# A change to a kernel

A Trainium2 kernel in raw Bass. Each change is traced through the code before it is run; then its result is given, and at the end why.

## The inputs

From the reference program:

~~~python
kernel_name = 'mk_flamingo_gated_d2_seqx_r4_f7f0a2'
~~~

The reference program's inputs, by name, type and shape:

~~~text
x: float32 [8, 256, 256]
ctx_1024: float32 [8, 120, 256]
mask_Bx1x1xS2_ff0: float32 [8, 1, 1, 120]
g_xattn: float32 [2]
g_ffn: float32 [2]
L0_xattn_Wq: float32 [256, 256]
L0_xattn_bq: float32 [256]
L0_xattn_Wk: float32 [256, 256]
L0_xattn_bk: float32 [256]
L0_xattn_Wv: float32 [256, 256]
L0_xattn_bv: float32 [256]
L0_xattn_Wo: float32 [256, 256]
L0_xattn_bo: float32 [256]
L0_ffn_router_w: float32 [256, 8]
L0_ffn_w_gate: float32 [8, 256, 688]
L0_ffn_w_up: float32 [8, 256, 688]
L0_ffn_w_down: float32 [8, 688, 256]
L1_xattn_Wq: float32 [256, 256]
L1_xattn_bq: float32 [256]
L1_xattn_Wk: float32 [256, 256]
L1_xattn_bk: float32 [256]
L1_xattn_Wv: float32 [256, 256]
L1_xattn_bv: float32 [256]
L1_xattn_Wo: float32 [256, 256]
L1_xattn_bo: float32 [256]
L1_ffn_router_w: float32 [8, 256]
L1_ffn_w1_all: float32 [8, 256, 256]
L1_ffn_w2_all: float32 [8, 256, 256]
~~~

## The kernel

This version passes the check below. Parts that the changes do not touch are left out, as marked.

~~~python
from contextlib import ExitStack
import concourse.bass as bass
from concourse import mybir
F32 = mybir.dt.float32
BF16 = mybir.dt.bfloat16
I32 = mybir.dt.int32
U32 = mybir.dt.uint32
ALU = mybir.AluOpType
ACT = mybir.ActivationFunctionType
X = mybir.AxisListType.X
P = 128
NEG = -1000000000.0
def need(eng, sem, value):
    if not isinstance(value, int) or value > 0:
        eng.wait_ge(sem, value)
def apart(eng, passed, *waits):
    for sem, v in waits:
        need(eng, sem, v)
    if any(not isinstance(v, int) for _, v in waits):
        eng.sem_inc(passed, 1)
def flamingo_kernel(nc, x, ctx_rows, mask, g_xattn, g_ffn, attn_w, attn_b, router_w, experts, out):
    NB, S, D = x.shape
# ... lines 23 to 26 left out
    KT = D // P
    NT = NB * S // P
    QT = S // P
    NU = NT
    Q4 = 32
    NE = router_w[0].shape[1]
    TOPK = 2
# ... lines 34 to 36 left out
    EARLY = 5
    N1 = -(-(EARLY * NT * P // NB * TOPK - NE * (P - 1)) // P)
    BLOCKS = (ROWS + NE * (P - 1)) // P
    NSEG = 2 * NE + 1
    REGION = NT * P + P
    DX = D + 2
# ... lines 43 to 45 left out
    assert QT == 2 and KT == 2 and N1 < BLOCKS
    xs_dram = nc.dram_tensor("xs_dram", [NE * REGION + P, DX], F32, kind="Internal").ap()
    ys_dram = nc.dram_tensor("ys_dram", [ROWS + BLOCKS * P, D], F32, kind="Internal").ap()
    es = ExitStack()
    with es:
# ... lines 51 to 100 left out
        zrow = q_flat[:, 2 * KT * 2 * S - DX:2 * KT * 2 * S]
# ... lines 102 to 119 left out
        full_j = share[:, 2240:2240 + N1 * NE].rearrange("p (j e) -> p j e", e=NE)
        full_n, full_at, full_u = (share[:, 2400 + n * NE:2400 + (n + 1) * NE] for n in range(3))
        full_x, full_t = (share[:, 2432 + n * N1:2432 + (n + 1) * N1] for n in range(2))
# ... lines 123 to 125 left out
        rest_cmp = q_flat[:, 432:432 + (BLOCKS - N1) * NSEG]
# ... lines 127 to 129 left out
        rest_j, rest_x, rest_k = (q_flat[:, 960 + n * 32:960 + n * 32 + BLOCKS - N1] for n in range(3))
# ... lines 131 to 152 left out
        pad_i = sb("pad_i", [P, NE], I32)
# ... lines 154 to 171 left out
        jrow = sb("jrow", [P, N1])
        jrow_x = sb("jrow_x", [P, N1])
        rest_no = sb("rest_no", [P, BLOCKS - N1])
        lower = sb("lower", [P, 2 * NE, 2 * NE])
        mhalf = sb("mhalf", [P, QT])
        ps = es.enter_context(nc.psum_tensor("ps", [P, 8, 512], F32))
# ... lines 178 to 192 left out
        D_pad = sem("pads_scattered")
# ... lines 194 to 231 left out
        d_pad = sem("pad_rows_ready")
# ... lines 233 to 241 left out
        g_z = sem("zeros_ready")
# ... lines 243 to 255 left out
        def x2_psum(G):
            if G % NU == NU - 1:
                return ps[:, 5, KT * P:2 * KT * P] if G < NU else ps[:, 2, 0:KT * P]
            return ps[:, 6, 0:KT * P]
        LAST_LOGITS = ((7, 6, 3), (5, 5, 5))
        def rank_psum(B, n):
            return ps[:, 3, n * NE:(n + 1) * NE]
        FILL_V = {0: 2, 1: 3, 4: 4, 5: 5, 6: 6, 7: 7}
        def at(u):
            return u // 2, u % 2 == 0, u // 2 + 1 < NB
        def run_blocks(l, step):
            for j in range(BLOCKS):
                step(j, j % U3, j == 0, j == BLOCKS - 1)
        J0 = (0, BLOCKS)
        def uses(l, j):
            return j // U3 + BLOCKS // U3 * l
        def scattered(B):
            return D_sc[B % NB], 64 * (B // NB + 1)
        UP = [[(0, 0, 344), (1, HID[0], 344), (2, 344, 344), (3, HID[0] + 344, 344)], [(0, 0, HID[1])]]
        REST = (HID[0] - P) // (KD[0] - 1)
        DOWN = [[(0, 0, P)] + [(c, P + (c - 1) * REST, REST) for c in range(1, KD[0])],
                [(c, c * P, P) for c in range(KD[1])]]
        assert DOWN[0][-1][1] + REST == HID[0] and REST < P
        def load_expert(eng, l, e):
            loaded = L_last if l == 0 and e == NE - 1 else L_exp
            slot = w_all[:, bass.ds(e * EW[l], EW[l])]
            ups, down = experts[l][:-1], experts[l][-1]
            dst = slot[:, 0:KT * UPW[l]].rearrange("p (k n) -> p k n", k=KT)
            for i, w in enumerate(ups):
                eng.dma_start(dst[:, :, i * HID[l]:(i + 1) * HID[l]],
                              w[bass.ds(e, 1), :, :].rearrange("e (k p) n -> p (e k) n", p=P)).then_inc(loaded, 16)
            dst = slot[:, KT * UPW[l]:EW[l]].rearrange("p (c n) -> p c n", c=KD[l])
            if l == 0:
                eng.dma_start(dst[:, 0, :], down[bass.ds(e, 1), 0:P, :].rearrange("e p n -> p (e n)")).then_inc(loaded, 16)
                eng.dma_start(dst[0:REST, 1:KD[0], :],
# ... lines 291 to 296 stand in the diff
            def load_att(l, i, s):
                sp.dma_start(w_att[:, i, :, :], attn_w[l][i].rearrange("(k p) n -> p k n", p=P)).then_inc(s, 16)
            def load_wo(l):
                for m in range(2):
                    sp.dma_start(w_att[64 * m:64 * m + 64, 3, :, :],
                                 attn_w[l][3][P * m:P * m + P, :].rearrange("(h r) n -> r h n", h=2)).then_inc(L_wo, 16)
            def load_ctx(h):
                sp.dma_start(ctx_sb[0:K, 4 * h:4 * h + 4, :],
                             ctx_rows[4 * h:4 * h + 4, :, :].rearrange("b k d -> k b d")).then_inc(L_ctx[h], 16)
            load_ctx(0)
            sp.dma_start(x_sb[:, 0:2, :], xv[:, 0:2, :]).then_inc(L_x[0], 16)
            load_att(0, 1, L_wk)
            load_att(0, 0, L_wq)
            load_att(0, 2, L_wv)
            q_b, k_b, v_b, o_b = attn_b[0]
            sp.dma_start(bv[:, :], v_b.unsqueeze(0).to_broadcast([P, D])).then_inc(L_vr, 16)
            sp.dma_start(x_sb[:, 2:4, :], xv[:, 2:4, :]).then_inc(L_x[1], 16)
            load_ctx(1)
            load_wo(0)
            sp.dma_start(bo[:, :], o_b.unsqueeze(0).to_broadcast([P, D])).then_inc(L_gates, 16)
            sp.dma_start(wr[:, 0, :, :], router_w[0].rearrange("(k p) n -> p k n", p=P)).then_inc(L_vr, 16)
            for i, (a, z) in enumerate(((4, 8), (8, 16))):
                sp.dma_start(x_sb[:, a:z, :], xv[:, a:z, :]).then_inc(L_x[i + 2], 16)
            q_b, k_b, v_b, o_b = attn_b[1]
            sp.dma_start(bq[:, 1, :], q_b).then_inc(L_small1, 16)
            sp.dma_start(bk[:, 1, :], k_b).then_inc(L_small1, 16)
            sp.dma_start(wr[:, 1, :, :], router_w[1].rearrange("(k p) n -> p k n", p=P)).then_inc(L_small1, 16)
            for l in range(2):
                for e in range(NE - 1 if l == 0 else NE):
                    sp.wait_ge(p_o, NU * l + min(1 + 2 * e, NU - 3))
                    if l == 0 and e == NE - 2:
                        sp.wait_ge(p_k, 4)
                        sp.wait_ge(p_v, NB)
                    load_expert(sp, l, e)
                def load_block(j):
                    J, u = J0[l] + j, j % U3
                    if j >= U3:
                        sp.wait_ge(b_x, J - U3 + 1)
                        sp.wait_ge(d_xid, J - U3 + 1)
                    row = sp.value_load(xrow_i[0:1, j:j + 1], min_val=0, max_val=NE * REGION)
                    sp.dma_start(xg[:, u, :], xs_dram[bass.ds(row, P), :]).then_inc(L_xg[u], 16)
                sp.wait_ge(d_l1, 14 * (l + 1))
                for b in range(EARLY):
                    sp.wait_ge(*scattered(NB * l + b))
                sp.wait_ge(p_q, 2 * NB * (l + 1))
                for j in range(2):
                    load_block(j)
                if l == 0:
                    sp.wait_ge(p_pv[1], NU)
                    load_expert(sp, 0, NE - 1)
                sp.wait_ge(d_c, NU * (l + 1))
                for j in range(2, N1 - 5):
# ... lines 349 to 359 stand in the diff
                    load_att(1, 1, L_wk)
                    load_att(1, 0, L_wq)
                    load_att(1, 2, L_wv)
                    load_wo(1)
                    sp.dma_start(bv[:, :], v_b.unsqueeze(0).to_broadcast([P, D])).then_inc(L_b1, 16)
                    sp.dma_start(bo[:, :], o_b.unsqueeze(0).to_broadcast([P, D])).then_inc(L_b1, 16)
                sp.wait_ge(D_pad, 16 * (NE * (l + 1) + 1))
                for b in range(EARLY, NB):
                    sp.wait_ge(*scattered(NB * l + b))
                sp.wait_ge(d_l2, 19 * (l + 1))
                if l == 0:
                    load_ctx(0)
                    load_ctx(1)
                for j in range(N1, BLOCKS):
                    load_block(j)
                for u in range(U3):
                    sp.wait_ge(D_y[u], 16 * BLOCKS // U3 * (l + 1))
                for b in range(NB):
                    sp.dma_start(yg[:, b, :, :, :].rearrange("p t k d -> p t (k d)"),
                                 ys_dram[b * QT * P * TOPK:(b + 1) * QT * P * TOPK, :].rearrange(
                                     "(t p k) d -> p t (k d)", t=QT, k=TOPK)).then_inc(D_gl[b], 16)
            ov = out.rearrange("b (t p) d -> p b t d", p=P)
            for b in range(NB):
                sp.wait_ge(d_comb, NT + 2 * (b + 1))
                sp.dma_start(ov[:, b, :, :], x_sb[:, 2 * b:2 * b + 2, :]).then_inc(D_out[b % 2], 16)
            sp.wait_ge(D_out[0], 16 * NB // 2)
            sp.wait_ge(D_out[1], 16 * NB // 2)
        @block.gpsimd
        def _(g):
            g.memset(ident[:], 0.0).then_inc(C_id, 1)
            g.memset(hmask[:], 1.0).then_inc(C_g, 1)
            g.memset(mhalf[:], -0.5).then_inc(C_g, 1)
            g.memset(sel[:], 0.0).then_inc(C_g, 1)
            g.wait_ge(C_id, 1)
            g.affine_select(out=ident[:], in_=ident[:], compare_op=ALU.not_equal, fill=1.0, base=0,
# ... lines 395 to 414 left out
            def late_consts():
# ... lines 416 to 423 left out
                ramp(eR[:], NE, REGION, 0, 0).then_inc(C_g, 1)
                ramp(thr[:], NT, P, P, 0).then_inc(C_g, 1)
                ramp(jrow[:], N1, 1, 0, 0).then_inc(C_g, 1)
                ramp(jrow_x[:], N1, P, -REGION, 0).then_inc(C_g, 1)
                ramp(tokid[:], NT, TOPK * P, 0, TOPK).then_inc(C_g, 1)
                ramp(spare[:], BLOCKS, P, ROWS, 1).then_inc(C_g, 1)
                ramp(rest_no[:], BLOCKS - N1, 1, 0, 0).then_inc(C_g, 1)
                g.memset(seg_row[:, 2 * NE:NSEG], float(NE * REGION)).then_inc(C_g, 1)
                g.memset(seg_off[:, 0:1], 0.0).then_inc(C_g, 1)
                g.wait_ge(C_g, 27)
            def part_consts():
                g.tensor_copy(ident_b[:], ident[:]).then_inc(C_sel, 1)
                g.tensor_copy(sel_sum[:], sel[:]).then_inc(C_sum, 1)
                for n in range(4):
                    for part in range(1, 3):
                        g.wait_ge(C_sum, 2 * n + part)
                        g.affine_select(out=sel_sum[:], in_=sel_sum[:], compare_op=ALU.not_equal, fill=-1.0,
                                        base=-Q4 * n - 4 * part, pattern=[[-1, 4]], channel_multiplier=1).then_inc(C_sum, 1)
# ... lines 442 to 462 left out
            def scatter_rows(B, t, k):
                s = (NU * (B // NB) + 2 * (B % NB)) % 6
                g.indirect_dma_start(xs_dram, bass.IndirectOffsetOnAxis(ap=slot_now[:, B % 2, t, k:k + 1], axis=0),
# ... lines 466 to 478 left out
            def store_block(l, j):
# ... lines 480 to 482 left out
                g.indirect_dma_start(ys_dram, bass.IndirectOffsetOnAxis(ap=dest_i[:, u:u + 1], axis=0),
                                     y_sb[:, u, :], None).then_inc(D_y[u], 16)
            for l in range(2):
# ... lines 486 to 507 left out
                g.memset(zrow, 0.0).then_inc(g_z, 1)
                g.wait_ge(g_z, 2 * l + 1)
                g.memset(zrow[:, D:D + 1], 1000000.0).then_inc(g_z, 1)
# ... lines 511 to 530 left out
        def _(a):
# ... lines 532 to 542 left out
            for l in range(2):
# ... lines 544 to 610 left out
                    a.wait_ge(L_gates, 48)
                    a.activation(tg[:, :], gates[:, :], ACT.Tanh).then_inc(C_a, 1)
                    xnT_evac(B0 + 1, 6)
                    ctx_evac(1)
                else:
                    ctx_evac(0)
                    ctx_evac(1)
                    for h in range(2):
                        for m in range(KT):
                            k_evac(h, m)
                    ln1_apply(B0)
                    xnT_evac(B0, 2)
                    q_evac(B0, (3, 1))
                    ln1_apply(B0 + 1)
                    xnT_evac(B0 + 1, 6)
                max_evac(G0)
                if l == 0:
                    a.wait_ge(C_v, 2)
                for u in range(NU):
                    b, even, nxt = at(u)
                    B, G = B0 + b, G0 + u
                    if not even and b + 2 < NB:
                        ln1_apply(B + 2)
                    exp(G, 0)
                    exp(G, 1)
                    if u + 1 < NU:
                        max_evac(G + 1)
                    if even and nxt:
                        q_evac(B + 1, (2, 3))
                    if l == 0 and u in (2, 3):
                        k_evac(1, u - 2)
                    if not even and b + 2 < NB:
                        xnT_evac(B + 2, 2)
                    if u >= 2:
                        x2_evac(G - 2)
# ... lines 646 to 651 stand in the diff
                def blk0(j, u, first, last):
                    for q in range(2):
                        a.wait_ge(b_up, 4 * j + 2 * q + 1)
                        need(a, e_h, 2 * j - 1 + q)
                        a.activation(act_sb[:, 344 * q:344 * q + 344], ps[:, 2 * q, 0:344], ACT.Silu).then_inc(e_act, 1)
                    if j < 2:
                        x2_evac(G1 - 1 + j)
                    a.wait_ge(b_hT, 2 * j + 1)
                    need(a, b_y, j)
# ... lines 661 to 666 stand in the diff
                    a.wait_ge(b_hT, 2 * BLOCKS + j + 1)
                    need(a, b_y, BLOCKS + j - 1)
                    a.copy(hT[:, KD[1] * (j % 2):KD[1] * (j % 2) + KD[1], :],
                           ps[:, 4, 0:HID[1]].rearrange("p (c n) -> p c n", c=KD[1])).then_inc(e_hT, 1)
                def y_evac(j):
                    a.wait_ge(b_y, BLOCKS + j + 1)
                    a.wait_ge(D_y[j % U3], 16 * uses(1, j))
                    if j == 0:
                        a.wait_ge(d_c, 2 * NU)
                    a.copy(y_sb[:, j % U3, :], ps[:, 6, 0:D]).then_inc(e_y, 1)
                def blk1(j, u, first, last):
                    a.wait_ge(b_up, 4 * BLOCKS + j + 1)
                    a.wait_ge(e_h, 2 * BLOCKS + j - 1)
                    a.activation(act_pair[:, j % 2, :], ps[:, j % 2, 0:HID[1]], ACT.Relu).then_inc(e_act, 1)
                    if j >= 1:
                        hT_evac(j - 1)
                    if j >= 2:
                        y_evac(j - 2)
                    if j == 0:
                        x2_evac(G1 - 1)
                    if j == 1:
# ... lines 688 to 693 stand in the diff
                        hT_evac(j)
                        y_evac(j - 1)
                        y_evac(j)
                run_blocks(l, (blk0, blk1)[l])
        @block.vector
        def _(v):
            v.memset(mask_f, 0.0).then_inc(C_mf, 1)
            v.memset(cumb[:], 0.0)
            def first_consts():
                v.wait_ge(C_g, 9)
                v.tensor_reduce(emask[:, :], hmask[:, :].rearrange("p (g e) -> p e g", e=2), X, ALU.add).then_inc(C_e, 1)
                v.tensor_reduce(mk[:, 0:1], sel[:, 0:3], X, ALU.add).then_inc(C_e, 1)
                v.tensor_reduce(mk[:, 1:2], sel[:, 1:3], X, ALU.add).then_inc(C_e, 1)
                v.wait_ge(C_e, 1)
                v.tensor_scalar(qs[:, :], emask[:, :], 0.25, None, ALU.mult).then_inc(C_qs, 1)
                v.wait_ge(C_qs, 1)
            def query_bias(l):
                v.wait_ge(*((L_qk, 32) if l == 0 else (L_small1, 48)))
                v.tensor_tensor(bq4[:, l, :, :], bq[:, l, :].unsqueeze(2).to_broadcast([P, KT, 2]),
                                qs[:, :].unsqueeze(1).to_broadcast([P, KT, 2]), ALU.mult).then_inc(C_q, 1)
            def split_mask(piece):
                a, z = ((0, 2), (2, 4), (4, NB))[piece]
                part_f, part_hi, at_ = mask_f[:, a:z, :], mask_hi[:, a:z, :], 6 * piece
                if piece == 0:
                    v.wait_ge(L_mask, 64)
                    v.wait_ge(C_e, 3)
                v.tensor_scalar(part_f, part_f, mk[:, 0:1], -NEG, ALU.mult, ALU.mult).then_inc(d_m, 1)
                v.wait_ge(d_m, at_ + 1)
                for part in range(1, 3):
                    v.tensor_copy(part_hi, part_f).then_inc(d_m, 1)
                    v.wait_ge(d_m, at_ + 2 * part)
                    v.scalar_tensor_tensor(out=part_f, in0=part_hi, scalar=mk[:, 1:2] if part == 1 else sel[:, 2:3], in1=part_f,
                                           op0=ALU.mult, op1=ALU.add).then_inc(d_m, 1)
                    v.wait_ge(d_m, at_ + 2 * part + 1)
                v.tensor_copy(mask3[:, a:z, :], part_f).then_inc(d_m, 1)
            def split_bias(l):
                v.tensor_scalar(bo[:, :], bo[:, :], mk[:, 0:1], -0.25, ALU.mult, ALU.mult).then_inc(d_bo, 1)
                v.wait_ge(d_bo, 5 * l + 1)
                for part in range(1, 3):
                    v.tensor_copy(bo_rows[:, :], bo[:, :]).then_inc(d_bo, 1)
                    v.wait_ge(d_bo, 5 * l + 2 * part)
                    v.scalar_tensor_tensor(out=bo[:, :], in0=bo_rows[:, :], scalar=mk[:, 1:2] if part == 1 else sel[:, 2:3],
                                           in1=bo[:, :], op0=ALU.mult, op1=ALU.add).then_inc(d_bo, 1)
                    v.wait_ge(d_bo, 5 * l + 2 * part + 1)
                v.tensor_copy(bo_rows[:, :], bo[:, :]).then_inc(C_bo, 1)
            for l in range(2):
# ... lines 740 to 777 left out
                def divide(G):
                    for h in range(2):
                        v.wait_ge(p_pv[h], G + 1)
                    v.transpose(ctx_q[:, 0:4 * P], ps[:, 4, :]).then_inc(d_ct, 1)
                    v.wait_ge(d_ct, G + 1)
                    v.reciprocal(recT[:, :, :], ctx_q[:, DH:4 * P - DH].rearrange("p (e r) -> p e r", e=2)[:, :, 0:7 * Q4 + 1:Q4]
                                 ).then_inc(d_rec, 1)
                    v.wait_ge(d_rec, G + 1)
                    v.tensor_tensor(ctx_n.rearrange("p (n e d) -> p e n d", n=8, e=2),
                                    ctx_q[:, :].rearrange("p (e r) -> p e r", e=2)[:, :, 0:8 * Q4].rearrange(
                                        "p e (n c) -> p e n c", n=8)[:, :, :, 0:DH],
                                    recT[:, :, :].unsqueeze(3).to_broadcast([P, 2, 8, DH]), ALU.mult).then_inc(d_cn, 1)
                    v.wait_ge(d_cn, G + 1)
                    need(v, p_o, G - 1)
                    v.transpose(cT[:, G % 2, :, :].rearrange("p k q -> p (k q)"), ctx_n).then_inc(d_c, 1)
# ... lines 793 to 829 left out
                def route2(B):
                    b = B % NB
                    v.wait_ge(p_rk, B + 1)
                    if b == EARLY - 1 or b == NB - 1:
                        v.tensor_copy((cnt_early if b < NB - 1 else cnt)[:, :], rank_psum(B, 2)).then_inc(d_cnt, 1)
                    v.tensor_tensor(rk[:, :, :], ps[:, 3, 0:2 * NE].rearrange("p (t e) -> p t e", t=2),
                                    eR[:, :].unsqueeze(1).to_broadcast([P, 2, NE]), ALU.add).then_inc(d_rk, 1)
                    v.wait_ge(d_rk, B + 1)
                    v.tensor_tensor(prod[:, :, :, :], onehot[:, :, :, :],
                                    rk[:, :, :].unsqueeze(2).to_broadcast([P, 2, TOPK, NE]), ALU.mult).then_inc(d_r2, 1)
                    v.tensor_tensor(cumb[:, :], cumb[:, :], maskb[:, 0, :], ALU.add).then_inc(d_cum, 1)
                    v.wait_ge(d_r2, 2 * B + 1)
                    v.tensor_reduce(slotf[:, :, :], prod[:, :, :, :], X, ALU.add).then_inc(d_r2, 1)
                    v.wait_ge(d_cum, 2 * B + 1)
                    v.tensor_tensor(cumb[:, :], cumb[:, :], maskb[:, 1, :], ALU.add).then_inc(d_cum, 1)
                    v.wait_ge(d_r2, 2 * B + 2)
                    if B >= 2:
                        v.wait_ge(*scattered(B - 2))
                    v.tensor_copy(slot_now[:, B % 2, :, :], slotf[:, :, :]).then_inc(d_slot, 1)
                def list_full(part):
                    F = 14 * l
                    if part == 0:
# ... lines 852 to 862 left out
                        v.tensor_tensor(full_j, jrow[:, :].unsqueeze(2).to_broadcast([P, N1, NE]),
                                        full_at.unsqueeze(1).to_broadcast([P, N1, NE]), ALU.is_ge).then_inc(d_l1, 1)
                        v.tensor_scalar(full_u, full_at, -1.0, float(N1), ALU.mult, ALU.add).then_inc(d_l1, 1)
                        v.wait_ge(d_l1, F + 5)
                        v.tensor_reduce(be[:, 0:N1], full_j, X, ALU.add).then_inc(d_l1, 1)
                        v.wait_ge(d_l1, F + 6)
                        v.scalar_tensor_tensor(out=used[:, :], in0=full_u, scalar=0.0, in1=full_n, op0=ALU.max, op1=ALU.min).then_inc(d_l1, 1)
                    if part == 1:
                        v.wait_ge(d_l1, F + 7)
                        v.tensor_tensor(full_j, full_j, full_at.unsqueeze(1).to_broadcast([P, N1, NE]), ALU.mult).then_inc(d_l1, 1)
# ... lines 873 to 881 left out
                        v.scalar_tensor_tensor(out=xrow_i[:, 0:N1], in0=be[:, 0:N1], scalar=float(REGION), in1=full_t,
                                               op0=ALU.mult, op1=ALU.add).then_inc(d_l1, 1)
                        v.tensor_scalar(woff_i[:, 0:N1], be[:, 0:N1], float(EW[l]), None, ALU.mult).then_inc(d_l1, 1)
                def x_evac(j):
                    J, u = J0[l] + j, j % U3
                    v.wait_ge(b_x, J + 1)
                    if j == 0:
                        v.wait_ge(d_l1, 14 * (l + 1))
                    need(v, d_dest, J - U3 + 1)
                    v.scalar_tensor_tensor(out=xid[:, u:u + 1], in0=xg[:, u, D + 1:D + 2], scalar=be[:, j:j + 1],
                                           in1=xg[:, u, D:D + 1], op0=ALU.not_equal, op1=ALU.add).then_inc(d_xid, 1)
                    need(v, b_up, 4 * j if l == 0 else 4 * BLOCKS + j)
                    v.tensor_copy(xgT[:, :, :], ps[:, 2 if j == 0 else 7, 0:KT * P].rearrange("p (k n) -> p k n", k=KT)).then_inc(e_x, 1)
# ... lines 895 to 897 left out
                    first_consts()
                    query_bias(0)
                    split_mask(0)
                    ln1_stats(B0 + 1)
                    values(B0, 6)
                else:
                    query_bias(1)
                    v.wait_ge(L_b1, 32)
                    split_bias(1)
                    combine(0, 0)
                    v.wait_ge(d_comb, 2)
                    ln1_stats(B0)
                    for b in range(4):
                        values(B0 + b, BANK_V[b % 3])
                    combine(0, 1)
                    v.wait_ge(d_comb, 4)
                    ln1_stats(B0 + 1)
                    for b in range(4, 6):
                        values(B0 + b, BANK_V[b % 3])
                row_max(G0, 0)
                row_max(G0, 1)
                split_max(G0)
                if l == 0:
                    v.wait_ge(L_mcol, 16)
                    v.tensor_scalar(mask_col[0:K, :], mask_col[0:K, :], NEG, None, ALU.mult).then_inc(C_v, 2)
                    values(B0 + 1, 4)
                else:
                    values(B0 + 6, 4)
                    values(B0 + 7, 5)
                for u in range(NU):
                    b, even, nxt = at(u)
                    B, G = B0 + b, G0 + u
                    if u + 1 < NU:
                        row_max(G + 1, 0)
                        row_max(G + 1, 1)
# ... lines 933 to 938 stand in the diff
                        route2(B - 2)
                    if even and b + 2 < NB:
                        if l == 1:
                            combine(0, b + 2)
                            v.wait_ge(d_comb, 2 * (b + 2) + 2)
                        ln1_stats(B + 2)
                    if even and b >= 2:
                        route1(B - 2)
                    if l == 0 and u == 0:
                        v.wait_ge(C_a, 1)
# ... lines 949 to 962 stand in the diff
                    if part == 0:
                        v.wait_ge(d_cnt, 2 * l + 2)
                        v.tensor_tensor(rest_e, cnt[:, :].unsqueeze(2).to_broadcast([P, NE, NT]),
                                        thr[:, :].unsqueeze(1).to_broadcast([P, NE, NT]), ALU.is_ge).then_inc(d_l2, 1)
                    if part == 1:
                        v.wait_ge(d_l2, F + 1)
                        v.tensor_reduce(rest_n, rest_e, X, ALU.add).then_inc(d_l2, 1)
                        v.wait_ge(d_l2, F + 2)
                        v.scalar_tensor_tensor(out=rest_over, in0=rest_n, scalar=-float(P), in1=cnt[:, :],
                                               op0=ALU.mult, op1=ALU.add).then_inc(d_l2, 1)
                    if part == 2:
                        v.wait_ge(d_l1, 14 * (l + 1))
                        v.tensor_tensor(rest_len[:, 0:NE], rest_n, used[:, :], ALU.subtract).then_inc(d_l2, 1)
                        v.scalar_tensor_tensor(out=seg_row[:, NE:2 * NE], in0=rest_n, scalar=float(P), in1=eR[:, :],
                                               op0=ALU.mult, op1=ALU.add).then_inc(d_l2, 1)
                        v.wait_ge(d_l2, F + 3)
                        v.tensor_scalar(rest_len[:, NE:2 * NE], rest_over, 0.0, None, ALU.is_gt).then_inc(d_l2, 1)
                    if part == 3:
                        v.wait_ge(d_l2, F + 6)
                        v.tensor_tensor(rest_c, lower[:, :, :], rest_len.unsqueeze(1).to_broadcast([P, 2 * NE, 2 * NE]),
                                        ALU.mult).then_inc(d_l2, 1)
                        v.wait_ge(d_l2, F + 7)
                        v.tensor_reduce(rest_at[:, 0:2 * NE], rest_c, X, ALU.add).then_inc(d_l2, 1)
                    if part == 4:
                        v.wait_ge(d_l2, F + 8)
                        v.tensor_tensor(rest_at[:, 2 * NE:NSEG], rest_at[:, 2 * NE - 1:2 * NE], rest_len[:, 2 * NE - 1:2 * NE],
                                        ALU.add).then_inc(d_l2, 1)
                        v.wait_ge(d_l2, F + 9)
                        v.tensor_scalar(rest_j, rest_no[:, :], rest_at[:, 2 * NE:NSEG], None, ALU.min).then_inc(d_l2, 1)
                        v.scalar_tensor_tensor(out=seg_off[:, 1:NSEG + 1], in0=rest_at, scalar=-float(P), in1=seg_row[:, :],
                                               op0=ALU.mult, op1=ALU.add).then_inc(d_l2, 1)
                    if part == 5:
                        v.wait_ge(d_l2, F + 10)
                        v.tensor_tensor(cmp, rest_j.unsqueeze(2).to_broadcast([P, n2, NSEG]),
                                        rest_at.unsqueeze(1).to_broadcast([P, n2, NSEG]), ALU.is_ge).then_inc(d_l2, 1)
                        v.wait_ge(d_l2, F + 11)
                        v.tensor_tensor(rest_d, seg_off[:, 1:NSEG + 1], seg_off[:, 0:NSEG], ALU.subtract).then_inc(d_l2, 1)
                    if part == 6:
# ... lines 1001 to 1003 left out
                        v.scalar_tensor_tensor(out=be[:, N1:BLOCKS], in0=cmp[:, :, NE], scalar=-float(NE), in1=rest_k,
                                               op0=ALU.mult, op1=ALU.add).then_inc(d_l2, 1)
                    if part == 7:
                        v.wait_ge(d_l2, F + 15)
                        v.tensor_tensor(cmp, cmp, rest_d.unsqueeze(1).to_broadcast([P, n2, NSEG]), ALU.mult).then_inc(d_l2, 1)
                    if part == 8:
# ... lines 1010 to 1012 left out
                        v.scalar_tensor_tensor(out=xrow_i[:, N1:BLOCKS], in0=rest_j, scalar=float(P), in1=rest_x,
                                               op0=ALU.mult, op1=ALU.add).then_inc(d_l2, 1)
                        v.tensor_scalar(woff_i[:, N1:BLOCKS], be[:, N1:BLOCKS], float(NE), float(EW[l]),
# ... lines 1016 to 1027 left out
                    v.scalar_tensor_tensor(out=zsum[:, :], in0=zsum[:, :], scalar=1e-6 if l == 0 else 0.0, in1=wcomb[:, :, 0],
                                           op0=ALU.mult, op1=ALU.add).then_inc(C_v, 1)
                    v.wait_ge(C_v, 2 + 6 * l + 3)
                    v.reciprocal(zsum[:, :], zsum[:, :]).then_inc(C_v, 1)
                    v.wait_ge(C_v, 2 + 6 * l + 4)
                    v.tensor_scalar(zsum[:, :], zsum[:, :], tg[:, 2 + l:3 + l], None, ALU.mult).then_inc(C_v, 1)
                    v.wait_ge(C_v, 2 + 6 * l + 5)
                    v.tensor_tensor(wcomb[:, :, :], top8[:, :, 0:TOPK], zsum[:, :].unsqueeze(2).to_broadcast([P, NT, TOPK]),
                                    ALU.mult).then_inc(C_v, 1)
                    v.wait_ge(C_v, 2 + 6 * l + 6)
                def block_rows(j):
                    J, u = J0[l] + j, j % U3
                    v.wait_ge(d_xid, J + 1)
                    need(v, D_y[u], 16 * uses(l, j))
                    v.tensor_tensor(dest_i[:, u:u + 1], xid[:, u:u + 1], spare[:, j:j + 1], ALU.min).then_inc(d_dest, 1)
                def y_evac(j):
                    block_rows(j)
                    v.wait_ge(b_y, j + 1)
                    if j == 0:
                        v.wait_ge(d_c, NU)
                    v.tensor_copy(y_sb[:, j % U3, :], ps[:, 6, 0:D]).then_inc(e_y, 1)
                G1, B1 = G0 + NU - 1, B0 + NB - 1
                def counts_done():
                    v.wait_ge(d_cnt, 2 * l + 2)
                    v.tensor_tensor(pad_i[:, :], cnt[:, :], eR[:, :], ALU.add).then_inc(d_pad, 1)
                    v.wait_ge(d_cum, 2 * NB * (l + 1))
                    v.memset(cumb[:], 0.0)
                def beside0(j):
                    if j == 0:
                        route2(B1 - 1)
                        logits_copy(G1 - 1, LAST_LOGITS[l][1])
                    if j == 1:
                        logits_copy(G1, LAST_LOGITS[l][2])
                        route1(B1)
                        top_shift()
# ... lines 1063 to 1079 stand in the diff
                    if j == 4:
                        route2(B1)
                        counts_done()
                    if j == 5:
                        top_shift()
                    if 5 <= j <= 7:
                        for part in range(3):
                            list_rest(3 * (j - 5) + part)
                    if j == 8:
                        top_weights()
                def blk0(j, u, first, last):
                    if first:
                        logits_copy(G1 - 2, LAST_LOGITS[l][0])
                        route1(B1 - 1)
                    for q in range(2):
                        v.wait_ge(e_act, 2 * j + q + 1)
                        v.wait_ge(b_up, 4 * j + 2 * q + 2)
                        need(v, b_hT, 2 * j)
                        v.tensor_tensor(h_sb[:, 344 * q:344 * q + 344], act_sb[:, 344 * q:344 * q + 344],
                                        ps[:, 2 * q + 1, 0:344], ALU.mult).then_inc(e_h, 1)
                    if first:
                        residual(G1)
                    if not last:
                        if j + 1 == N1:
                            v.wait_ge(d_l2, 19)
                        x_evac(j + 1)
                    if not first:
                        y_evac(j - 1)
                    v.wait_ge(b_hT, 2 * j + 2)
                    need(v, b_y, j)
                    v.tensor_copy(hT[:, 4, :], ps[:, 5, 0:P])
                    v.tensor_copy(hT[0:REST, 5, :], ps[0:REST, 5, P:2 * P]).then_inc(e_hTv, 1)
                    if last:
                        y_evac(j)
                    beside0(j)
                def blk1(j, u, first, last):
                    if j >= 2:
                        block_rows(j - 2)
                    if not last:
                        if j + 1 == N1:
                            v.wait_ge(d_l2, 38)
                        x_evac(j + 1)
# ... lines 1122 to 1134 left out
        def _(t):
            t.wait_ge(C_id, 2)
            for l in range(2):
# ... lines 1138 to 1252 left out
                def idle_products(n, bank):
                    for _ in range(n):
                        t.matmul(ps[:, bank, 0:4 * K], ident_b[:, :], sel_rows[:, :, :].rearrange("p j k -> p (j k)"),
                                 start=True, stop=True)
# ... lines 1257 to 1317 left out
                for u in range(NU):
# ... lines 1319 to 1332 left out
                    if u == NU - 1:
                        idle_products(8, 7)
                    elif l == 1 and even and u >= 2:
                        idle_products(2, 7)
# ... lines 1337 to 1339 left out
                        t.wait_ge(a_x2, G - 2)
                    if l == 0 and u == 0:
                        t.wait_ge(a_ctx, 4)
                        t.wait_ge(d_v, 2)
                    if l == 1 and u == 0:
                        t.wait_ge(d_v, 2 * NB)
                    if l == 0 and u - 1 in FILL_V:
                        t.wait_ge(d_v, FILL_V[u - 1] + 1)
                    if l == 0 and u - 1 in (2, 3):
                        t.wait_ge(a_k, u)
                    shifted(G)
                    if u + 1 < NU:
                        t.wait_ge(d_max[0], G + 2)
                    if u >= 3:
                        route(G - 3, 1)
                    if u == 1:
                        t.wait_ge(L_wo, 32 * (l + 1))
                        t.wait_ge(C_bo, l + 1)
                    if u >= 1:
                        out_proj(G - 1)
                    if u + 1 < NU:
                        t.wait_ge(d_max[1], G + 2)
                    if even and nxt:
                        q_proj(B + 1, 0, 2)
                    if not even and b + 2 < NB:
                        x_t(B + 2, 2)
                    if not even and b >= 2:
                        ranks(B - 2)
                    if u + 1 < NU:
                        max_t(G + 1)
                    values(G, 0)
                    if even and nxt:
                        q_proj(B + 1, 1, 3)
                    values(G, 1)
# ... lines 1374 to 1382 stand in the diff
                        k_proj(1, u - 2)
                G1, B1 = G0 + NU - 1, B0 + NB - 1
                t.wait_ge(d_o, G1)
                t.wait_ge(d_lg, G1 - 2)
                t.wait_ge(d_rk, B1 - 1)
                t.wait_ge(L_exp, 16 * (4 * (NE - 1) if l == 0 else 4 * (NE - 1) + 2 * NE))
                OTHERS = -(-(EARLY * NT * P // NB * (TOPK - 1) - (NE - 1) * (P - 1)) // P)
                def last_ranks(B):
                    t.wait_ge(d_rk, B)
                    ranks(B)
                def up(j, off):
                    t.wait_ge(e_x, J0[l] + j + 1)
                    for n, (bank, col, w) in enumerate(UP[l]):
                        if l == 0:
                            need(t, e_h, 2 * j - 1 + n // 2) if n % 2 else need(t, e_act, 2 * j - 1 + n // 2)
                        else:
                            t.wait_ge(e_act, 2 * BLOCKS + j - 1)
                            bank = j % 2
                        if l == 0 and n == 3 and j in (1, 3):
                            t.wait_ge(d_rk, B1 + j // 2)
                        if l == 0 and n == 3 and j == 2:
                            t.wait_ge(d_lg, G1 + 1)
                        for k in range(KT):
                            i = t.matmul(ps[:, bank, 0:w], xgT[:, k, :], w_all[:, bass.ds(off + (k * UPW[l] + col - EW[l]), w)],
                                         start=(k == 0), stop=(k == KT - 1))
                        i.then_inc(b_up, 1)
                def h_t0(j):
                    t.wait_ge(e_h, 2 * j + 2)
                    if j == 0:
                        t.wait_ge(d_ct, NU)
                    need(t, e_hT, j)
                    for c, at_, _ in DOWN[0]:
                        if c == 4:
                            i.then_inc(b_hT, 1)
                            need(t, e_hTv, j)
# ... lines 1418 to 1432 left out
                def down(j, off):
# ... lines 1434 to 1439 left out
                    for c, _, r in DOWN[l]:
                        i = t.matmul(ps[:, 6, 0:D], hT[0:r, c + KD[1] * (j % 2) * l, :],
                                     w_all[0:r, bass.ds(off + (KT * UPW[l] + c * D - EW[l]), D)],
                                     start=(c == 0), stop=(c == KD[l] - 1))
                    i.then_inc(b_y, 1)
                def weights(j):
                    if j == N1:
                        t.wait_ge(d_l2, 19 * (l + 1))
                    return t.value_load(woff_i[0:1, j:j + 1], min_val=EW[l], max_val=NE * EW[l])
                offs = {}
                def blk0(j, u, first, last):
# ... lines 1451 to 1455 left out
                    if j == 1:
                        last_ranks(B1 - 1)
                        route(G1 - 1, LAST_LOGITS[l][1])
                    if j == 2:
                        route(G1, LAST_LOGITS[l][2])
                    if j == 3:
                        last_ranks(B1)
                    up(j, offs[j])
                    if j == 0:
                        x2_t(G1 - 1)
                        out_proj(G1)
                        t.wait_ge(d_lg, G1 - 1)
                    if j == 1:
                        t.wait_ge(e_hTv, 1)
                        x2_t(G1)
                    if not last:
                        block_t(j + 1)
                    if not first:
                        down(j - 1, offs[j - 1])
                    if last:
                        h_t0(j)
                        down(j, offs[j])
                def blk1(j, u, first, last):
                    offs[j] = weights(j)
                    up(j, offs[j])
                    if j == 0:
                        x2_t(G1 - 1)
                    if j == 2:
                        t.wait_ge(d_o, G1 + 1)
                        x2_t(G1)
                    if not last:
                        block_t(j + 1)
                    if j == 0:
                        out_proj(G1)
                    if j >= 1:
                        h_t1(j - 1)
# ... lines 1492 to 1500 stand in the diff
                    if j == 4:
                        last_ranks(B1)
                    if last:
                        h_t1(j)
                        down(j - 1, offs[j - 1])
                        down(j, offs[j])
                run_blocks(l, (blk0, blk1)[l])
def kernel(**inputs):
    import numpy as np
    import concourse.bacc as bacc
    from concourse.bass_utils import run_bass_kernel_spmd
    nc = bacc.Bacc("TRN2", target_bir_lowering=False, num_devices=1)
    arrays = {}
    def dram(name, a):
        a = np.ascontiguousarray(a)
        arrays[name] = a
        return nc.dram_tensor(name, a.shape, mybir.dt.from_np(a.dtype), kind="ExternalInput").ap()
    I = {k: np.asarray(v) for k, v in inputs.items()}
    attn_w, attn_b, router_w, experts = [], [], [], []
    for l in range(2):
        ws = [I[f"L{l}_xattn_W{c}"] for c in "qkvo"]
        attn_w.append([dram(f"w{c}{l}", w.T if l else w) for c, w in zip("qkvo", ws)])
        bs = [I[f"L{l}_xattn_b{c}"] for c in "qkvo"]
        attn_b.append([dram(f"b{c}{l}", b.reshape(2, 128).T if c in "qk" else b) for c, b in zip("qkvo", bs)])
    router_w = [dram("router0", I["L0_ffn_router_w"]), dram("router1", I["L1_ffn_router_w"].T)]
    experts = [[dram("gate0", I["L0_ffn_w_gate"]), dram("up0", I["L0_ffn_w_up"]), dram("down0", I["L0_ffn_w_down"])],
               [dram("w1", I["L1_ffn_w1_all"]), dram("w2", I["L1_ffn_w2_all"])]]
    x = dram("x", I["x"])
    ctx_rows = dram("ctx", I["ctx_1024"])
    mask = dram("mask", I["mask_Bx1x1xS2_ff0"].reshape(8, 120))
    out = nc.dram_tensor("out", x.shape, F32, kind="ExternalOutput").ap()
    flamingo_kernel(nc, x, ctx_rows, mask, dram("g_xattn", I["g_xattn"]), dram("g_ffn", I["g_ffn"]),
                    attn_w, attn_b, router_w, experts, out)
    r = run_bass_kernel_spmd(nc, [arrays], core_ids=[0])
    return r.results[0]["out"]
~~~

## The check

Each version is built for the chip and then run in the instruction-level simulator with its race detector on. The run must end, and the outputs must be finite and agree with the reference within bounds. A version can fail by a data race, a semaphore race, a deadlock, NaN or inf, wrong values, a read of memory that it has not written, or a refusal by the build. The simulator fills memory that was never written with NaN and refuses most reads of bytes that still belong to an earlier tile. The race detector takes semaphore waits and drains, with what follows from them, as order. Queue order serves between TensorE's matmuls and transposes, except in the row-tile case below; on another engine it does not order a compute instruction's write after an earlier compute instruction's read, whatever the distance. It also counts as data races, when nothing orders them, two engines on one PSUM bank and 32-partition quadrant, reads included; two matmuls from different row tiles of one tiling mode into one bank and quadrant; and two Pool instructions in which different Q7 cores both read or both write the same 16 partitions, the cores being counted from each operand's start partition. A wait on an engine's compute instruction covers its earlier compute instructions. Most reads of SBUF or PSUM bytes last written under another tensor's name are refused, padding included.

## Change 1, to the kernel above

~~~diff
--- before.py
+++ after.py
@@ -291,6 +291,9 @@
                               down[bass.ds(e, 1), P:HID[0], :].rearrange("e (c p) n -> p (e c) n", p=REST)).then_inc(loaded, 16)
             else:
                 eng.dma_start(dst, down[bass.ds(e, 1), :, :].rearrange("e (c p) n -> p (e c) n", p=P)).then_inc(loaded, 16)
+        def write_pad(eng, e):
+            row = eng.value_load(pad_i[0:1, e:e + 1], min_val=0, max_val=NE * REGION - P)
+            eng.dma_start(xs_dram[bass.ds(row, P), :], zrow).then_inc(D_pad, 16)
         @block.sync
         def _(sp):
             xv = x.rearrange("b (t p) d -> p (b t) d", p=P)
@@ -349,11 +352,9 @@
                     load_block(j)
                 sp.wait_ge(d_pad, l + 1)
                 sp.wait_ge(g_z, 2 * l + 2)
-                for e in range(NE):
-                    if e % 2 == 0:
-                        load_block(N1 - 5 + e // 2)
-                    row = sp.value_load(pad_i[0:1, e:e + 1], min_val=0, max_val=NE * REGION - P)
-                    sp.dma_start(xs_dram[bass.ds(row, P), :], zrow).then_inc(D_pad, 16)
+                for e in range(NE // 2):
+                    load_block(N1 - 5 + e)
+                    write_pad(sp, e)
                 load_block(N1 - 1)
                 if l == 0:
                     sp.dma_start(xs_dram[NE * REGION:NE * REGION + P, :], zrow).then_inc(D_pad, 16)
@@ -646,6 +647,10 @@
                     if u >= 1:
                         ln2_apply(G - 1)
                 G1 = G0 + NU - 1
+                def last_pad(n):
+                    a.wait_ge(d_pad, l + 1)
+                    a.wait_ge(g_z, 2 * l + 2)
+                    write_pad(a, NE // 2 + n)
                 def top_exp():
                     a.wait_ge(d_top, l + 1)
                     a.activation(top8[:, :, :], top8[:, :, :], ACT.Exp).then_inc(f_exp, 1)
@@ -661,6 +666,8 @@
                     a.copy(hT[:, 0:4, :], ps[:, 4, 0:4 * P].rearrange("p (c n) -> p c n", c=4)).then_inc(e_hT, 1)
                     if first:
                         ln2_apply(G1)
+                    if 4 <= j < 4 + NE // 2:
+                        last_pad(j - 4)
                     if last:
                         top_exp()
                 def hT_evac(j):
@@ -688,6 +695,8 @@
                         ln2_apply(G1)
                     if j == 2:
                         x2_evac(G1)
+                    if 5 <= j < 5 + NE // 2:
+                        last_pad(j - 5)
                     if j == 6:
                         top_exp()
                     if last:
@@ -933,6 +942,9 @@
                         split_max(G + 1)
                     if u >= 1:
                         residual(G - 1)
+                    if u == NU - 1:
+                        divide(G)
+                        x_evac(0)
                     if u >= 3:
                         logits_copy(G - 3, 1)
                     if not even and b >= 2:
@@ -949,14 +961,13 @@
                         split_bias(0)
                     if l == 0 and u in (1, 3):
                         split_mask(1 + u // 2)
-                    divide(G)
+                    if u < NU - 1:
+                        divide(G)
                     if l == 0 and u in FILL_V:
                         values(B0 + FILL_V[u], 5)
                     if u == NU - 2:
                         list_full(0)
                         list_full(1)
-                    if u == NU - 1:
-                        x_evac(0)
                 def list_rest(part):
                     F, n2 = 19 * l, BLOCKS - N1
                     cmp = rest_cmp[:, 0:n2 * NSEG].rearrange("p (j v) -> p j v", v=NSEG)
@@ -1063,17 +1074,17 @@
                     if j == 2:
                         route2(B1)
                         counts_done()
-                    if 3 <= j <= 11:
-                        list_rest(j - 3)
+                    if 3 <= j <= 7:
+                        for part in range(2 * (j - 3), min(2 * (j - 3) + 2, 9)):
+                            list_rest(part)
                 def beside1(j):
                     if j == 0:
                         residual(G1)
                         logits_copy(G1 - 2, LAST_LOGITS[l][0])
                         route1(B1 - 1)
-                    if j == 1:
-                        route2(B1 - 1)
                     if j == 2:
                         logits_copy(G1 - 1, LAST_LOGITS[l][1])
+                        route2(B1 - 1)
                     if j == 3:
                         logits_copy(G1, LAST_LOGITS[l][2])
                         route1(B1)
@@ -1374,9 +1385,11 @@
                     if u >= 2:
                         x2_t(G - 2)
                     if u == NU - 1:
+                        idle_products(2, 2)
                         route(G - 2, LAST_LOGITS[l][0])
-                        idle_products(4, 2)
+                        idle_products(5, 2)
                         block_t(0)
+                        idle_products(3, 0)
                     if l == 0 and u in FILL_V:
                         v_proj(B0 + FILL_V[u], 5)
                     if l == 0 and u in (2, 3):
@@ -1492,9 +1505,10 @@
                     if j >= 2:
                         down(j - 2, offs[j - 2])
                     if j == 1:
-                        last_ranks(B1 - 1)
                         t.wait_ge(d_lg, G1 - 1)
                         route(G1 - 1, LAST_LOGITS[l][1])
+                    if j == 2:
+                        last_ranks(B1 - 1)
                     if j == 3:
                         t.wait_ge(d_lg, G1)
                         route(G1, LAST_LOGITS[l][2])
~~~

### Trace

1. The diff, hunk by hunk.
 - New helper `write_pad(eng, e)`: `pad_i`, `zrow`, `xs_dram`, `D_pad`.
 - Sync: the pad loop shrinks to `NE // 2` trips, each loading block `N1 - 5 + e` and writing pad e.
 - Scalar: `last_pad(n)` waits on `d_pad` and `g_z`, then writes pad `NE // 2 + n`. It is called in `blk0` from j = 4 and in `blk1` from j = 5.
 - Vector, u = NU-1: `divide(G)` and `x_evac(0)` move ahead of `logits_copy(G - 3, 1)` and `route2(B - 2)`.
 - `beside0`: two `list_rest` parts per block for j = 3..7.
 - `beside1`: `route2(B1 - 1)` moves from j = 1 to j = 2, after a logits copy.
 - Tensor: idle products become 2 in bank 2, 5 in bank 2 and 3 in bank 0. `last_ranks(B1 - 1)` moves to j = 2 in `blk1`.

2. Sizes. The mask has 8 rows, and `QT == 2` gives NB = 8 and NT = NU = 16. The spacing of `full_n, full_at, full_u` (2400 to 2432) fits NE = 8. Then N1 = ceil((5*16*128/8*2 - 8*127)/128) = ceil(1544/128) = 13. With ROWS = 4096, BLOCKS = 5112 // 128 = 39.

3. Pad coverage. The old loop loaded blocks 8, 9, 10, 11 at even e, and block 12 after it. The new loop loads 8..11 with pads 0..3, and block 12 still follows. Scalar writes pads 4..7 at j = 4..7 (layer 0) and 5..8 (layer 1). Each pad is written once.

4. `D_pad` count. Layer 0: 4 from Sync, 4 from Scalar, plus the one at `NE * REGION`, so 9 * 16 = 144. The wait is `16 * (NE * (l + 1) + 1)` = 144. Layer 1 adds 8 * 16, giving 272 = 16 * 17. Two issuing engines share the semaphore, but the printed wait takes the full total, so no partial count can satisfy it. Scalar's layer-1 pads come long after Sync's layer-0 wait, which gates the blocks from 13 on. The Trainium skill's DMA page says only the full increment shows that data landed; the total gives exactly that.

5. Legality. A plain DMA issued from Scalar is HWDGE, and SBUF to DRAM without a cast suits it. `zrow` is 258 wide, equal to DX. `pad_i` is written by `counts_done` with `d_pad`, and `zrow` by Pool with `g_z` to 2l+2; `last_pad` waits on both before `write_pad` reads either.

6. Can Scalar hang on `d_pad` in layer 0? At j = 4 it needs Vector's `beside0(2)`, whose `route2(B1)` needs `last_ranks(B1)` on Tensor at j = 3. That needs `route2(B1 - 1)` from `beside0(0)` and `route1(B1)` from `beside0(1)`. Tensor's j = 3 work ahead of it uses products of earlier blocks. Nothing there needs Scalar past its j = 4 hT copy.

7. Layer 1: Scalar j = 5 needs `beside1(4)`, hence `last_ranks(B1)` at the end of Tensor's j = 4. Before that stand `h_t1(3)`, which takes Scalar's j = 3 output, and `down(2)`, which takes `hT_evac(2)`, also j = 3. No cycle. Pool's lines before the memsets are left out; they stand ahead of the later Pool work in the layer body, and Sync waits on the same `g_z` value before block 8.

8. Reuse across layers. Does layer 1 overwrite `zrow`, `pad_i` or the padded rows while Scalar's DMAs still run? Sync's wait for 144 covers those DMAs before it issues `load_ctx` for layer 1 and loads block 13, and layer 1's compute follows from the blocks after that. The rest lists in `q_flat` end near 960 + 96 = 1056 and `zrow` starts at 2048 - 258 = 1790, so `list_rest` beside the pads is disjoint.

9. The Vector move at u = 15. `x_evac(0)` waits on `b_x`, from Tensor's `block_t(0)`. Does anything Tensor does before `block_t(0)` wait on the now later `logits_copy(G - 3, 1)` or `route2(B - 2)`? `ranks(B - 2)` needs `route1(B - 2)` at u = 14 and the previous `route2` at u = 13. `values(G, …)` needs Scalar's exps. `route(G - 2, …)` goes to bank 7 or 5, not bank 1, and its body is left out. After the loop Tensor has an explicit `t.wait_ge(d_lg, G1 - 2)`, which would be redundant if that route already waited for this copy; `blk1` also prints its `d_lg` waits outside `route`. No cycle shows.

10. Sync's side: block 0 needs `scattered` for batches 0..4. `route2` for batch 4 runs at u = 2*(4+2)+1 = 13, and `list_full` at u = 14 brings `d_l1` to 14. The batch left for u = 15 is 5, not needed. `p_q`'s last projection is at u = 12. `divide(G)` needs `p_pv` and `p_o` of G-1, both reached without the delayed copies.

11. Idle products in bank 2: only `route(G - 2)` separates the new pair from the old position. Bank 2's printed late use is `q_evac(B + 1, (2, 3))` at u = 12; the scores at u = 14 need its result. `x_evac(0)` reads bank 2 after `b_x`, and the idle products behind `block_t(0)` go to bank 0, so they miss it.

12. Bank 0: who may still read it? Its attention users are left out. `q_proj` and `x_t` name 2 and 3, `route` 1, ranks 3, `divide` 4, x2 5 and 6. Writing into bank 1 follows the `d_max[0]` wait, which puts raw scores and their consumers there. `values(G, 1)` consumes the exps and precedes the products. `up(0)` writes bank 0 soon afterwards; its waits on `d_o` and `d_lg` would matter only if `out_proj` or logits used bank 0, which no printed line shows.

13. `list_rest` in pairs: parts 0,1 | 2,3 | 4,5 | 6,7 | 8. Each part waits on `d_l2` for the previous one, layer 1 already runs three together, and `x_evac(13)` comes at j = 12 with its own `d_l2` wait.

14. `beside1(2)`: `logits_copy(G1 - 1)` uses the Tensor route of j = 1; `route2(B1 - 1)` uses ranks issued at j = 2, after `d_rk` >= B1 - 1. Tensor's j = 3 wait `d_lg` >= G1 is met by that copy. `last_ranks(B1)` at j = 4 needs `d_rk` >= B1, met at j = 2. `route1(B1)` at j = 3 rewrites what `route2` read; `onehot` is closed by the `d_r2` wait. For `maskb`, the second `cumb` add is not waited on inside `route2`; `route1`'s body is left out, and its dependent steps need own-engine waits that would cover that add.

15. Weighing: no printed line yields a fault. The riskiest new accesses are the bank 0 products, covered by `values(G, 1)` following the exps, and Scalar's pad DMAs, closed by the `d_pad` and `g_z` waits and the full `D_pad` total. The forecast is a pass, with a bank conflict or data race as the leftover risk.

Verdict before the run: it passes the check (chance of passing: 77 in 100).

### Result

The version passed the check. It also gave the right result on a Trainium2 chip.

## Why change 1 passed

A near version failed with a data race:

~~~text
PsumBankConflict: PSUM bank conflict (core 0): DVE READ(ps) and the earlier PE WRITE(ps) both use PSUM bank 3, partitions 0-31, and nothing orders them: the earlier instruction is PE instruction #1242 and engine DVE is only synchronized with PE instructions through #1239.
Prior Instruction I-9263 :  PE Matmult out=[dt.float32@ps_set+1536:[[4096, 128], [1, 480]]] in=[dt.bfloat16@sel_rows_set:[[480, 128], [1, 480]], dt.bfloat16@ident_b_set:[[128, 128], [1, 128]]] start_tensor_calc=True stop_tensor_calc=True tile_size=(128, 128) tile_position=(0, 0) 
[cut]
~~~

From that version to this one:

~~~diff
--- before.py
+++ after.py
@@ -1390,5 +1390,5 @@
                         idle_products(5, 2)
                         block_t(0)
-                        idle_products(3, 3)
+                        idle_products(3, 0)
                     if l == 0 and u in FILL_V:
                         v_proj(B0 + FILL_V[u], 5)
~~~

The easiest break is the bank that takes the three idle products behind `block_t(0)`. At u = NU-1 Vector runs `x_evac(0)`, which waits on `b_x` from `block_t(0)`, and only then `route2(B - 2)`, which reads ranks through `ps[:, 3, 0:2 * NE]`. Its `t`-side order is the `p_rk` wait plus that `b_x` wait; neither reaches products issued after the block transpose.

The line that keeps it right is `idle_products(3, 0)`. The near version had `idle_products(3, 3)`, and its message reports a PE write at `ps_set+1536` (3 * 512, bank 3, 480 columns from `sel_rows`) against a DVE read of bank 3, with DVE synchronized only through #1239 and the product at #1242. The DVE instruction is cut; it is likely the `rk` read in `route2`.

The next printed Tensor write to bank 3, in layer 0's `up(0)` or layer 1's `last_ranks(B1 - 1)`, comes after `t.wait_ge(d_rk, B1 - 1)`, which is exactly that read's count; the idle products stand ahead of that wait. In bank 0, `up(0)` follows in TensorE queue order and Scalar's printed reads wait on `b_up`.

The deciding rule is the checker's bank-and-quadrant rule, stated in the message; the Trainium skill's PSUM page says such overlap is a hardware error on the chip too.

The trace in hindsight. The forecast was right. Step 12 came closest to the deciding point and step 15 ranked it first, but its account of bank 0 rests on left-out lines (`exp`, `shifted`, `values`). Step 11 tested only `x_evac(0)` against the products behind `block_t(0)`, and step 9 took the delayed `route2(B - 2)` only as a deadlock question, so the bank 3 read was not set against them.

Step 12, "x2 5 and 6", is false: `x2_psum` gives bank 2 to layer 1's last unit, so the banks are 5, 6 and 2; bank 0 stays untouched. Its "`route` 1" is short as well: `LAST_LOGITS` also sends `route` to banks 7, 6, 3 and 5, again not to bank 0.

Steps 7, 9 and 14 also lean on left-out bodies (Pool's lines, `route`, `route1`). The passing run settles their doubts for the checker, and the bank 0 doubt with them.

To carry over. When filler matmuls are placed behind a block whose completion another engine waits on, and that engine's PSUM reads are moved after the wait, check that the filler's bank is not one those reads still use before Tensor's next wait on them.
